# A change to a kernel

A Trainium2 kernel in raw Bass. Each change is traced through the code before it is run; then its result is given, and at the end why.

## The inputs

From the reference program:

~~~python
kernel_name = 'mk_adaln_ffn_d1_seqx_r4_bf0c65'
~~~

The reference program's inputs, by name, type and shape:

~~~text
x: float32 [32, 64, 1024]
cond_128: float32 [32, 128]
fside_S_0: float32 [64]
L0_cond_weight: float32 [64, 16, 9]
L0_cond_c_weight: float32 [64, 128]
L0_ffn_A_w: float32 [512, 1024]
L0_ffn_B_w: float32 [1024, 512]
L0_ffn_Wq_w: float32 [16, 1024]
L0_ffn_keys: float32 [64, 16]
~~~

## The kernel

This version passes the check below. Parts that the changes do not touch are left out, as marked.

~~~python
from contextlib import ExitStack
import concourse.bass as bass
from concourse import mybir
ALU = mybir.AluOpType
ACT = mybir.ActivationFunctionType
F32 = mybir.dt.float32
F32R = mybir.dt.float32r
P = 128
TAKEN = -float(2**127)
SCALING = 2.0
NT = 16
TW = 5
TS = 4
FP = 4
NP = (NT - 2 - FP) // 2
TB = 3
LD = FP + 2 * NP
NN = 8
NG = 4
TG = NT // NG
NH = NN // 2
CI = 16
R = 8
LB = 128
NM = LB + 1
LK = LB // 2
L = 1024
J = 512
RD = 16
JQ = J + RD
HB = JQ // 2
E = 64
RANK = 8
JC = J // P
D = 128
SMALL_CW, SMALL_C, SMALL_B, SMALL_K, SMALL_KH, SMALL_M = 0, 64, 96, 100, 164, 228
SMALL = 229
def adaln_ffn(nc, x_blocks, x_rows, conv_w, a_wq, b_w, small, out):
    with ExitStack() as ctx:
        def sb(name, shape, dt=F32):
            return ctx.enter_context(nc.sbuf_tensor(name, shape, dt))
        def ps(name, shape):
            return ctx.enter_context(nc.psum_tensor(name, shape, F32))
        def sem(name):
            return ctx.enter_context(nc.semaphore(name))
        XB, XN = 3, 4
        XE, XO = NN * (LK + 1), NN * LK
        XS, XG = XE + XO, NH * NM
        XW = XS + XO
# ... lines 50 to 103 left out
        z_dram = nc.dram_tensor("z_dram", (2, 4, 32, 4, P), F32, kind="Internal").ap()
# ... lines 105 to 203 left out
        STEPS = 7
        A_DVE = (5, 7)
        A_POOL = 6
        A_ACT = tuple(r for r in range(R) if r not in A_DVE and r != A_POOL)
        def a_hi_done(r):
            if r == A_POOL:
                return s_ahp, 1
            return (s_ahd, A_DVE.index(r) + 1) if r in A_DVE else (s_ahi, A_ACT.index(r) + 1)
        def x_split_count(t, half=1):
            return 2 * t + half + 1 if t < 2 else t + 3
        BP = 4
        def w_lo_done(g):
            return (s_wlop, 1) if g == 1 else (s_wlo, max(g, 1))
        def b_lo_done(c):
            return (s_blo, c) if c else (s_blop, BP)
        def x_lo_done(t, half=1):
            return s_xlo, x_split_count(t, half)
        def x_come(t):
            if t >= TW:
                return s_xe[t % 2], 16 * ((t - TW) // 2 + 1)
            return s_xb[t % XB], 16 * (t // XB + (t % XB == 2))
        def x_slot(t):
            return x_blk[:, t % 2 * XW:(t % 2 + 1) * XW] if t >= TW else x_blk[:, t % XB * XS:(t % XB + 1) * XS]
        def w_src(g):
            return w_raw[:, g] if g < 2 else w_late[:, g - 2]
        def out_count(t, k):
            return 2 * (t if t < FP else t - 2 * NP) + k + 1
        def zt_first(t):
            return 4 * (t % 2)
        def zt_of(tile):
            return zt_raw[tile % 2].rearrange("j tb c tl -> j c tb tl")
        def zt_half(tile, half):
            return a_raw[:, tile % 2, 0:J].rearrange("j (tb x) -> j tb x", tb=4)[:, :, 64 * half:64 * half + 64]
        def zt_at(zt, first, count):
            return zt[:, first:first + count].rearrange("j b c (tb tl) -> j (b c) tb tl", tb=4)
        def sums_at(s):
            return z_sums[:, s].rearrange("j tb (c tl) -> j c tb tl", c=JC)
        def pair_banks(m):
            if m == NP - 1:
                return p_conv[:, 0, :], p_conv[:, 1, :], p_conv[:, 2, :], p_t[:]
            return p_out[:, 0, :], p_out[:, 1, :], p_conv[:, 2, :], p_t[:]
        def rows_come(t):
            return s_xn[t % XN], 16 * (t // XN + 1)
        def x_part(x, t, half):
            if t == 0:
                return x[:, half * XG:(half + 1) * XG]
            if t == 1:
                return x[:, XE:XS] if half else x[:, 0:XE]
            return x[:, 0:XS] if t < TW else x[:, 0:3 * XO]
        def x_raw(t, half):
            return x_part(x_slot(t) if t < TW else x_slot(t)[:, NN:], t, half)
        def rows_done(t, ab=1):
            if t == 0:
                return s_hc, ab + 1
            return (s_hc, t + 2) if t < TW else (s_conv, 2 * t + ab + 1)
        def conv_rows(t, half=1):
            if t == 0 and half:
                return p_conv[:, 2, :].rearrange("q (ab kn) -> q ab kn", ab=2)
            return p_out[:] if t == 1 else p_conv[:, 0:2, 0:256] if t == 0 else p_conv[:, 0:2, :]
        def z_bank(t, k):
            return (p_out if t == 1 else p_z)[:, k, :]
        def u_bank(pair):
            return p_z[:, 1 - pair, :]
        def scores_at(t):
            return z_bank(t, 0)[:, HB:HB + (2 if t >= TS else 1) * E]
        def parts(t):
            if t == NT - 1:
                return ((p_out[:, 0, :], 0, 512), (p_out[:, 1, 0:256], 512, 768), (p_z[:, 0, 0:256], 768, 1024))
            return ((p_out[:, 0, :], 0, 512), (p_out[:, 1, :], 512, 1024))
        @block.sync
        def _(sp):
            def load_blocks(t):
                if t >= TW:
                    last = max(t - 2, TW - 1)
                    sp.wait_ge(s_xhi, x_split_count(last))
                    sp.wait_ge(*x_lo_done(last))
                elif t >= XB:
                    sp.wait_ge(s_xhi, x_split_count(t - XB))
                    sp.wait_ge(*x_lo_done(t - XB))
                sp.dma_start(x_slot(t)[:, 0:XS], x_blocks[t]).then_inc(x_come(t)[0], 16)
            def load_rows(t):
                if t >= XN:
                    sp.wait_ge(s_st[t % XN], 32 * (t // XN))
                else:
                    sp.wait_ge(*b_lo_done(t))
                sp.dma_start(x_nat[:, t % XN, :], x_rows[t]).then_inc(s_xn[t % XN], 16)
            def store(t, k):
                _, lo, hi = parts(t)[k]
                sp.wait_ge(s_added, out_count(t, k))
                sp.dma_start(out[t][:, lo:hi], x_nat[:, t % XN, lo:hi]).then_inc(s_st[t % XN], 16)
            def store_half(m, row, col, s):
                t, cols = FP + 2 * m + row, slice(col * J, (col + 1) * J)
                sp.wait_ge(s, m + 1)
                sp.dma_start(out[t][:, cols], x_nat[:, t % XN, cols]).then_inc(s_st[t % XN], 16)
            def load_b(k, rows, half):
                sp.dma_start(b_sums[(0, 1, 2, 1)[k]], b_w[:, 2 * rows:2 * rows + 2, half * J:(half + 1) * J]).then_inc(s_bt[k], 16)
# ... lines 300 to 313 left out
            def z_out(t):
                sp.wait_ge(s_zt, t + 1)
                if t >= 2:
                    sp.wait_ge(s_zi, 16 * (t - 1))
                for tb in range(4):
                    sp.dma_start(z_dram[t % 2, :, :, tb, :].rearrange("q jl x -> jl q x"),
                                 z_t[32 * tb:32 * tb + 32].rearrange("p (q x) -> p q x", q=4)).then_inc(s_zo, 16)
            def z_in(t):
                sp.wait_ge(s_zo, 64 * (t + 1))
                if 2 <= t < FP + 2:
                    sp.wait_ge(s_ztlo, t - 1)
                elif t >= FP + 2:
                    m = (t - FP - 2) // 2
                    sp.wait_ge(s_zsum, 3 * m + 3)
# ... lines 328 to 350 left out
            for i in range(3, NT):
# ... lines 352 to 355 left out
                if i <= FP + 1:
                    store(i - 3, 1)
                elif i >= FP + 4 and i % 2 == 0:
                    store_half(m, 0, 0, s_c11)
                elif i >= FP + 5:
                    store_half(m - 1, 1, 0, s_c21)
                if i == NT - 1:
# ... lines 363 to 368 left out
                if i <= FP + 1:
                    store(i - 2, 0)
                elif i == FP + 2:
                    store(FP - 1, 1)
                elif i % 2 == 0:
                    store_half(m, 0, 1, s_c12)
                    store_half(m, 1, 1, s_c22)
                if i <= FP:
                    load_rows(i + 1)
                elif FP + 3 <= i < NT - 1 and i % 2:
                    load_rows(i - 1)
                    load_rows(i)
            store_half(NP - 1, 0, 0, s_c11)
            store_half(NP - 1, 0, 1, s_c12)
            store_half(NP - 1, 1, 1, s_c22)
            store(NT - 2, 0)
            store_half(NP - 1, 1, 0, s_c21)
            store(NT - 2, 1)
            for k in range(len(parts(NT - 1))):
# ... lines 388 to 405 left out
            def split_w(g):
                pool.wait_ge(s_whi, g + 1)
                nc.gpsimd.tensor_tensor(w_lo[:, g % 2], w_raw[:, g], w_hi[:, g % 2].bitcast(F32), ALU.subtract).then_inc(s_wlop, 1)
            def split_b(c, piece):
                cols = slice(piece * L // BP, (piece + 1) * L // BP)
                pool.wait_ge(s_bhi, c + 1)
                nc.gpsimd.tensor_tensor(b_lo[:, c, cols], b_raw[:, c, cols], b_hi[:, c, cols].bitcast(F32),
                                        ALU.subtract).then_inc(s_blop, 1)
# ... lines 414 to 417 left out
        def _(act):
            def high(dst, src, s):
                nc.scalar.activation(dst, src, ACT.Copy).then_inc(s, 1)
            def split_w(g):
                act.wait_ge(s_w[g], 16)
                if g >= 2:
                    act.wait_ge(s_conv, 2 * TG * (g - 1))
                high(w_hi[:, g % 2], w_src(g), s_whi)
            def split_x(t, half=1):
                if t < 2:
                    act.wait_ge((s_x0, s_x1)[t][half], 16)
                else:
                    act.wait_ge(*x_come(t))
                if t >= 2:
                    act.wait_ge(s_conv, 2 * (t - 1))
                if t >= TW:
                    act.wait_ge(s_xd, 2 * (t - TW + 1))
                high(x_part(x_hi[:, t % 2], t, half), x_raw(t, half), s_xhi)
            def sum_w(g):
                act.wait_ge(s_ws, g)
                if g >= 2:
                    act.wait_ge(s_conv, 2 * TG * (g - 1))
                high(ws_hi[:, g % 2], ws_raw[:], s_wshi)
# ... lines 441 to 454 left out
            def add_u_shared(t):
# ... lines 456 to 465 left out
                last.then_inc(s_cu, 1)
            def split_h(t):
                act.wait_ge(s_tr, 2 * (t + 1))
                if t >= 2:
                    act.wait_ge(s_z, t - 1)
                high(h_hi[:, t % 2], h_t[:], s_hhi)
            def split_a(r):
                act.wait_ge(s_a[r], 16)
                high(a_hi[:, r, :], a_raw[:, r, :], s_ahi)
            def split_b(c):
                act.wait_ge(s_b[c], 16)
                high(b_hi[:, c, :], b_raw[:, c, :], s_bhi)
            def split_z(t):
                if t == LD:
                    act.wait_ge(s_p2, NP)
                elif t == LD + 1:
                    act.wait_ge(s_p3, NP)
                elif t >= 2:
                    act.wait_ge(s_out, out_count(t - 2, 1))
                act.wait_ge(s_zi, 16 * (t + 1))
                high(zt_at(zt_hi, zt_first(t), 2), zt_of(t), s_zthi)
            def split_z1(m):
                if m:
                    act.wait_ge(s_p2, m)
                else:
                    act.wait_ge(s_out, out_count(FP - 2, 1))
                act.wait_ge(s_zi, 16 * (FP + 2 * m + 1))
                high(zt_at(zt_hi, 0, 2), zt_of(FP + 2 * m), s_z1hi)
            def split_z12(m):
                if m:
                    act.wait_ge(s_p6, m)
                act.wait_ge(s_zsum, 3 * m + 2)
                high(zt_at(zt_hi, 2, 2), sums_at(1), s_z12hi)
            def split_z34(m):
                if m:
                    act.wait_ge(s_p3, m)
                else:
                    act.wait_ge(s_out, out_count(FP - 1, 1))
                act.wait_ge(s_zsum, 3 * m + 3)
                high(zt_at(zt_hi, 4, 2), sums_at(0), s_z34hi)
            def split_z22(m):
                if m:
                    act.wait_ge(s_p4, m)
                act.wait_ge(s_zi, 16 * (FP + 2 * m + 2))
                high(zt_at(zt_hi, 6, 1), zt_of(FP + 2 * m + 1)[:, 2:4], s_z22hi)
            def split_bt(k):
                act.wait_ge(s_btsum, k + 1)
                high(bt_hi[:, k], b_sums[(0, 0, 1, 0)[k]], s_bthi)
            def copy_xy(m):
                x, y, _, _ = pair_banks(m)
                act.wait_ge(s_p1, m + 1)
                if m == 0:
                    act.wait_ge(s_added, out_count(FP - 1, 1))
                elif m < NP - 1:
                    act.wait_ge(s_c12, m)
                high(y, x, s_xy)
            def copy_yz(m):
                _, y, _, z = pair_banks(m)
                act.wait_ge(s_p6, m + 1)
                if m:
                    act.wait_ge(s_c21, m)
                high(z, y, s_yz)
            def copy_zx(m):
                x, _, _, z = pair_banks(m)
                act.wait_ge(s_p7, m + 1)
                act.wait_ge(s_c11, m + 1)
                high(x, z, s_zx)
            def take_q(i):
                act.wait_ge(s_zq, i + 1)
                if i == 0:
                    act.wait_ge(s_qz, 1)
                if 1 <= i < TS:
                    act.wait_ge(s_qtp, i)
                if i > TS:
                    act.wait_ge(s_qd, i - TS)
                query = z_bank(i, 1)[:, J - HB:HB]
                if i < TS:
                    high(q_w[:, 0:RD], query, s_q)
                else:
                    high(q_s[:].rearrange("t (k d) -> t k d", k=2), query.unsqueeze(1).to_broadcast([P, 2, RD]), s_q)
            def copy_q(i):
                act.wait_ge(s_qtp, i + 1)
                high(q_f[:], p_conv[:, 2, 0:P], s_qt)
            def split_q(i):
                act.wait_ge(s_qd, i - TS + 1)
                high(q_hi[:], q_x[:], s_qhi)
            def spread_q(i):
                act.wait_ge(s_qlo, i - TS + 1)
                act.wait_ge(s_scp, i)
                if i == TS:
                    act.wait_ge(s_qtz, 1)
                for b in range(4):
                    block = slice(32 * b, 32 * b + 32)
                    last = nc.scalar.activation(q_t[block, block], q_c[block, :], ACT.Copy)
                last.then_inc(s_qsp, 1)
            def split_keys():
                act.wait_ge(s_keys, 16)
                high(k_r[:, 0:E], sm[:, SMALL_K:SMALL_K + E], s_khi)
                high(k_hi[:], sm[:, SMALL_KH:SMALL_KH + E], s_khi)
            def exp(i):
                act.wait_ge(s_nm, i + 1)
                nc.scalar.activation(e_all[:], sc[:], ACT.Exp, bias=neg_max[:]).then_inc(s_e, 1)
            act.dma_start(sm[:, 0:SMALL_KH], small[:, 0:SMALL_KH]).then_inc(s_small, 16)
            split_w(0)
            split_x(0, 0)
            split_x(0, 1)
            split_x(1, 0)
            split_x(1, 1)
            add_u(0, 0)
            add_u(0, 1)
            split_x(2)
            split_h(0)
            for r in A_ACT:
                split_a(r)
            add_u(1)
            split_x(3)
            add_u(2)
            take_q(0)
            split_h(1)
            copy_q(0)
            add_u(3)
            exp(0)
            split_h(2)
            split_x(4)
            split_keys()
            take_q(1)
            split_w(1)
            copy_q(1)
            split_b(0)
            split_b(1)
            take_q(2)
            exp(1)
            copy_q(2)
            split_h(3)
            split_z(0)
            split_b(2)
            split_b(3)
            add_u(4)
            exp(2)
            sum_w(1)
            split_x(5)
            take_q(3)
            split_z(1)
            split_h(4)
            for i in range(3, NT):
                m = (i - FP - 3) // 2
                if i > 3:
                    take_q(i)
                if i < TS:
                    copy_q(i)
                else:
                    split_q(i)
                    spread_q(i)
                if i + 2 < NT:
                    add_u_shared(i + 2)
                exp(i)
                if i >= FP + 4 and i % 2 == 0:
                    copy_zx(m)
                if FP + 3 <= i < NT - 1 and i % 2:
                    copy_xy(m)
                if i == NT - 2:
                    copy_xy(NP - 1)
                if i <= FP:
                    split_z(i - 1)
                if i == FP + 1:
                    split_z1(0)
                if i >= FP + 2 and i % 2 == 0:
                    split_z12((i - FP - 2) // 2)
                if FP + 3 <= i < NT - 1 and i % 2:
                    split_z34(m)
                    split_z22(m)
                if i + 3 < NT:
                    split_x(i + 3)
                if i in (5, 7):
                    split_w(i // 2)
                    sum_w(i // 2)
                if i + 2 < NT:
                    split_h(i + 2)
                if TB <= i < TB + 4:
                    split_bt(i - TB)
                if FP + 3 <= i < NT - 1 and i % 2:
                    split_z1(m + 1)
                    copy_yz(m)
                if i == NT - 2:
                    split_z34(NP - 1)
                    split_z22(NP - 1)
            copy_yz(NP - 1)
            split_z(NT - 2)
            copy_zx(NP - 1)
            split_z(NT - 1)
        @block.tensor
        def _(pe):
            def direct(t, half, ab, k, first, last):
                w, x = ((w_hi, x_hi), (w_hi, x_lo), (w_lo, x_hi))[k]
                blocks = x[:, t % 2, half * XG:(half + 1) * XG] if t == 0 else x[:, t % 2, 0:XS]
                samples = NH if t == 0 else NN
                even, odd = blocks[:, 0:samples * (LK + 1)], blocks[:, samples * (LK + 1):]
                for s, part in enumerate((odd, even[:, samples:]) if ab else (even[:, 0:samples * LK], odd)):
                    mm = nc.tensor.matmul(conv_rows(t, half)[:, ab, :], w[:, t // TG % 2, s, :], part,
                                          start=first and s == 0, stop=last and s == 1)
                return mm
            def products_u(pair):
                pe.wait_ge(s_cw, pair + 1)
                for g in (2 * pair, 2 * pair + 1):
                    mm = nc.tensor.matmul(u_bank(pair)[:, g % 2 * P:g % 2 * P + SMALL_KH - SMALL_C], cw[:, g].rearrange("d r c -> d (r c)"),
                                          sm[:, SMALL_C:SMALL_KH], start=True, stop=True)
                mm.then_inc(s_up, 1)
            def conv_first():
                pe.wait_ge(s_whi, 1)
                pe.wait_ge(s_xhi, 1)
                for ab in range(2):
                    direct(0, 0, ab, 0, True, False)
                pe.wait_ge(*x_lo_done(0, 0))
                for ab in range(2):
                    direct(0, 0, ab, 1, False, False)
                pe.wait_ge(s_wlo, 1)
                for ab in range(2):
                    mm = direct(0, 0, ab, 2, False, True)
                mm.then_inc(s_conv, 1)
                pe.wait_ge(s_xhi, 2)
                for ab in range(2):
                    direct(0, 1, ab, 0, True, False)
                    direct(0, 1, ab, 2, False, False)
                    pe.wait_ge(*x_lo_done(0, 1))
                    mm = direct(0, 1, ab, 1, False, True)
                mm.then_inc(s_conv, 1)
            def conv_direct(t, ks):
                if 0 in ks:
                    pe.wait_ge(s_xhi, x_split_count(t))
                    if t == TG:
                        pe.wait_ge(s_whi, 2)
                    if t == 2:
                        pe.wait_ge(*rows_done(0, 0))
                    if t > 2:
                        pe.wait_ge(*rows_done(t - 1))
                for k in ks:
                    if k == 1:
                        pe.wait_ge(*x_lo_done(t))
                    if k == 2 and t == TG:
                        pe.wait_ge(*w_lo_done(1))
                    for ab in range(2):
                        mm = direct(t, 0, ab, k, k == 0, k == 1)
                        if k == 1:
                            mm.then_inc(s_conv, 1)
            def conv_products(t, dst, ws, part, onto):
                for k, (w, x) in enumerate(((ws[0], x_hi), (ws[1], x_hi), (ws[0], x_lo))):
                    if x is x_lo:
                        pe.wait_ge(*x_lo_done(t))
                    mm = nc.tensor.matmul(dst, w, x[:, t % 2, part * XO:(part + 1) * XO], start=k == 0 and not onto,
                                          stop=k == 2, skip_group_check=onto)
                return mm
            def conv_sum(t):
                g = t // TG
                if t == TW or t % TG == 0:
                    pe.wait_ge(s_wshi, g)
                    pe.wait_ge(s_wslo, g)
                    pe.wait_ge(s_whi, g + 1)
                    pe.wait_ge(*w_lo_done(g))
                pe.wait_ge(s_xhi, x_split_count(t))
                if t == TW:
                    pe.wait_ge(*rows_done(t - 1))
                else:
                    pe.wait_ge(s_tr, 2 * t)
                conv_products(t, p_conv[:, 1, :], (ws_hi[:, g % 2, :], ws_lo[:, g % 2, :]), 1, False).then_inc(s_cs, 1)
            def conv_pair(t):
                g = t // TG
                pe.wait_ge(s_cu, t - TW + 1)
                for ab in range(2):
                    conv_products(t, p_conv[:, ab, :], (w_hi[:, g % 2, ab, :], w_lo[:, g % 2, ab, :]),
                                  2 * (1 - ab), True).then_inc(s_conv, 1)
            def conv(t):
                conv_direct(t, (0, 2, 1))
            def z_product(t, k, banks, chunks):
                if chunks[0] == 0:
                    if k == 0 and 1 in banks:
                        pe.wait_ge(s_hhi, t + 1)
                        if t == 0:
                            pe.wait_ge(s_u, 2)
                        if t == 1:
                            pe.wait_ge(*rows_done(1))
                        if t == 2:
                            pe.wait_ge(s_zg, 2)
                        if t >= 3:
                            pe.wait_ge(s_zg, 2 * t - 1)
                    if k == 0 and 1 not in banks and t >= 3:
                        pe.wait_ge(s_zg, 2 * t)
                    if k == 1 and 1 in banks:
                        pe.wait_ge(s_hlo, t + 1)
                h, a = ((h_hi, a_hi), (h_lo, a_hi), (h_hi, a_lo))[k]
                for r in chunks:
                    if t == 0 and k == 0:
                        pe.wait_ge(*a_hi_done(r))
                    if t == 0 and k == 2:
                        pe.wait_ge(s_alo, r + 1)
                    for b in banks:
                        mm = nc.tensor.matmul(z_bank(t, b)[:, 0:HB], h[:, t % 2, r, :], a[:, r, b * HB:(b + 1) * HB],
                                              start=k == 0 and r == 0, stop=k == 2 and r == R - 1)
                        if k == 2 and r == R - 1:
                            mm.then_inc(s_zq if b else s_z, 1)
            def turn_q(i):
                pe.wait_ge(s_q, i + 1)
                if i == 0:
                    pe.wait_ge(s_ident, 1)
                    pe.wait_ge(s_u, 1)
                if i >= 1:
                    pe.wait_ge(s_qt, i)
                nc.tensor.transpose(p_conv[:, 2, 0:P], q_w[:], ident[:]).then_inc(s_qtp, 1)
            def scores(i):
                if i < TS:
                    pe.wait_ge(s_qt, i + 1)
                else:
                    pe.wait_ge(s_qsp, i - TS + 1)
                if i == TS:
                    pe.wait_ge(s_klo, 1)
                queries, keys = (q_t[:], k_r[:]) if i >= TS else (q_f[:], sm[:, SMALL_K:SMALL_K + E])
                nc.tensor.matmul(scores_at(i), queries, keys, start=True, stop=True).then_inc(s_scp, 1)
            def out_high(t, k):
                dst, start, stop = parts(t)[k]
                cols = slice(start, stop)
                if k == 0:
                    pe.wait_ge(s_zthi, out_count(t, 1) // 2)
                    pe.wait_ge(s_ztlo, out_count(t, 1) // 2)
                if t == LD:
                    pe.wait_ge((s_c22, s_c12)[k], NP - 1)
                elif k < 2 and t >= 1:
                    pe.wait_ge(s_added, out_count(t - 1, k))
                if t == 0:
                    pe.wait_ge(s_zg, 4)
                for c in range(JC):
                    if t == 0 and k == 0:
                        pe.wait_ge(s_bhi, c + 1)
                    block = zt_first(t) + c // 2
                    nc.tensor.matmul(dst, zt_hi[:, block, c % 2, :], b_hi[:, c, cols], start=c == 0, stop=False)
                    nc.tensor.matmul(dst, zt_lo[:, block, c % 2, :], b_hi[:, c, cols], start=False, stop=False)
            def out_low(t, k):
                dst, start, stop = parts(t)[k]
                for c in range(JC):
                    if t == 0 and k == 0:
                        pe.wait_ge(*b_lo_done(c))
                    mm = nc.tensor.matmul(dst, zt_hi[:, zt_first(t) + c // 2, c % 2, :], b_lo[:, c, start:stop], start=False, stop=c == JC - 1)
                mm.then_inc(s_out, 1)
            def out_part(t, k):
                out_high(t, k)
                out_low(t, k)
            def b_part(rows, half):
                at = slice(2 * rows, 2 * rows + 2), slice(half * J, (half + 1) * J)
                return b_hi[:, at[0], at[1]], b_lo[:, at[0], at[1]]
            def b_sum(k, m):
                if m == 0:
                    pe.wait_ge(s_bthi, k + 1)
                    pe.wait_ge(s_btlo, k + 1)
                return bt_hi[:, k], bt_lo[:, k]
            def product(dst, block, part, onto):
                high, low = part
                for c in range(2):
                    nc.tensor.matmul(dst, zt_hi[:, block, c, :], high[:, c, :], start=c == 0 and not onto, stop=False,
                                     skip_group_check=onto)
                    nc.tensor.matmul(dst, zt_lo[:, block, c, :], high[:, c, :], start=False, stop=False, skip_group_check=onto)
                for c in range(2):
                    mm = nc.tensor.matmul(dst, zt_hi[:, block, c, :], low[:, c, :], start=False, stop=c == 1, skip_group_check=onto)
                return mm
            def product_1(m):
                pe.wait_ge(s_z1hi, m + 1)
                pe.wait_ge(s_z1lo, m + 1)
                if m == 0:
                    pe.wait_ge(s_added, out_count(FP - 1, 0))
                elif m < NP - 1:
                    pe.wait_ge(s_c22, m)
                else:
                    pe.wait_ge(s_tr, 2 * NT)
                product(pair_banks(m)[0], 0, b_part(0, 0), False).then_inc(s_p1, 1)
            def product_5(m):
                pe.wait_ge(s_z12hi, m + 1)
                pe.wait_ge(s_z12lo, m + 1)
                if m:
                    pe.wait_ge(s_vadd, m)
                product(pair_banks(m)[2], 2, b_sum(0, m), False).then_inc(s_p5, 1)
            def product_2(m):
                pe.wait_ge(s_xy, m + 1)
                product(pair_banks(m)[0], 1, b_part(1, 0), True).then_inc(s_p2, 1)
            def product_6(m):
                if m == NP - 1:
                    pe.wait_ge(s_z12hi, m + 1)
                    pe.wait_ge(s_z12lo, m + 1)
                pe.wait_ge(s_xy, m + 1)
                product(pair_banks(m)[1], 3, b_sum(1, m), True).then_inc(s_p6, 1)
            def product_7(m):
                pe.wait_ge(s_z34hi, m + 1)
                pe.wait_ge(s_z34lo, m + 1)
                pe.wait_ge(s_yz, m + 1)
                product(pair_banks(m)[3], 4, b_sum(2, m), True).then_inc(s_p7, 1)
            def product_3(m):
                product(pair_banks(m)[1], 5, b_part(1, 1), True).then_inc(s_p3, 1)
            def product_4(m):
                pe.wait_ge(s_z22hi, m + 1)
                pe.wait_ge(s_z22lo, m + 1)
                pe.wait_ge(s_zx, m + 1)
                product(pair_banks(m)[3], 6, b_sum(3, m), True).then_inc(s_p4, 1)
# ... lines 864 to 875 left out
            conv_direct(3, (0,))
            turn_q(0)
            conv_direct(3, (2, 1))
            scores(0)
            for k in range(3):
                z_product(1, k, (1, 0), range(R))
            z_product(2, 0, (1,), range(R))
            turn_q(1)
            z_product(2, 1, (1,), range(R))
            scores(1)
            z_product(2, 2, (1,), range(R))
            z_product(2, 0, (0,), range(R))
            z_product(2, 1, (0,), range(R // 2))
            turn_q(2)
            z_product(2, 1, (0,), range(R // 2, R))
            z_product(2, 2, (0,), range(R))
# ... lines 892 to 897 left out
            for i in range(3, NT):
                m = (i - FP - 3) // 2
                for k in range(3):
                    z_product(i, k, (1,), range(R))
                if TS <= i < NT - 2:
                    conv_sum(i + 2)
                z_product(i, 0, (0,), range(R))
                z_product(i, 1, (0,), range(R))
                if i < TS:
                    turn_q(i)
                z_product(i, 2, (0,), range(R))
                if i < TS:
                    conv_sum(i + 2)
                scores(i)
                if i <= FP:
                    out_part(i - 2, 0)
                    conv_pair(i + 2)
                    out_part(i - 2, 1)
                elif i <= FP + 2:
                    out_part(FP - 1, i - FP - 1)
                    conv_pair(i + 2)
                elif i == NT - 2:
                    product_7(m)
                    product_3(m)
                    product_1(NP - 1)
                    product_4(m)
                elif i == NT - 1:
                    product_6(m)
                    product_5(m)
# ... lines 927 to 930 left out
                    product_4(m)
                elif i % 2:
                    product_1(m)
                    product_5(m)
# ... lines 935 to 947 left out
        def _(dve):
            def low(dst, src, hi, s):
                nc.vector.tensor_tensor(dst, src, hi.bitcast(F32), ALU.subtract).then_inc(s, 1)
            def split_w(g):
                dve.wait_ge(s_whi, g + 1)
                low(w_lo[:, g % 2], w_src(g), w_hi[:, g % 2], s_wlo)
            def split_x(t, half=1):
                dve.wait_ge(s_xhi, x_split_count(t, half))
                low(x_part(x_lo[:, t % 2], t, half), x_raw(t, half), x_part(x_hi[:, t % 2], t, half), s_xlo)
            def sum_w(g):
                dve.wait_ge(s_w[g], 16)
                nc.vector.tensor_tensor(ws_raw[:], w_src(g)[:, 0], w_src(g)[:, 1], ALU.add).then_inc(s_ws, 1)
            def split_ws(g):
                dve.wait_ge(s_wshi, g)
                low(ws_lo[:, g % 2], ws_raw[:], ws_hi[:, g % 2], s_wslo)
            def differ(t, ab):
                if ab == 0:
                    dve.wait_ge(*x_come(t))
                else:
                    dve.wait_ge(s_xd, 2 * (t - TW) + 1)
                blocks = x_slot(t)
                nc.vector.tensor_tensor(blocks[:, NN:XE] if ab else blocks[:, XS:XW], blocks[:, ab * NN:ab * NN + XO],
                                        blocks[:, XE:XS], ALU.subtract).then_inc(s_xd, 1)
            def turn_h(t, part):
                h_rows = h_t[:].rearrange("l k (n c) -> l n k c", n=NN)
                dve.wait_ge(*rows_done(t, part))
                if t >= 1 and part == 0:
                    dve.wait_ge(s_hhi, t)
                    dve.wait_ge(s_hlo, t)
                if t == 0:
                    half = slice(part * NH, (part + 1) * NH)
                    dst, src = h_rows[:, half], h_c[:, 0, half, :].rearrange("q n (k c) -> q n k c", c=CI)
                else:
                    dst = h_rows[:, :, part * R // 2:(part + 1) * R // 2, :]
                    if t < TW:
                        src = h_c[:, t % 2, :, part * LK:(part + 1) * LK].rearrange("q n (k c) -> q n k c", c=CI)
                    else:
                        src = p_conv[:, part].rearrange("q (k c n) -> q n k c", n=NN, c=CI)
                nc.vector.transpose(dst, src).then_inc(s_tr, 1)
            def split_h(t):
                dve.wait_ge(s_hhi, t + 1)
                low(h_lo[:, t % 2], h_t[:], h_hi[:, t % 2], s_hlo)
            def split_a(r):
                dve.wait_ge(*a_hi_done(r))
                low(a_lo[:, r, :], a_raw[:, r, :], a_hi[:, r, :], s_alo)
            def round_a(r):
                dve.wait_ge(s_a[r], 16)
                nc.vector.tensor_copy(a_hi[:, r, :], a_raw[:, r, :]).then_inc(s_ahd, 1)
            def split_b(c):
                dve.wait_ge(s_bhi, c + 1)
                low(b_lo[:, c, :], b_raw[:, c, :], b_hi[:, c, :], s_blo)
            def split_z(t):
                dve.wait_ge(s_zthi, out_count(t, 1) // 2)
                low(zt_at(zt_lo, zt_first(t), 2), zt_of(t), zt_at(zt_hi, zt_first(t), 2), s_ztlo)
            def split_z1(m):
                dve.wait_ge(s_z1hi, m + 1)
                low(zt_at(zt_lo, 0, 2), zt_of(FP + 2 * m), zt_at(zt_hi, 0, 2), s_z1lo)
            def split_z12(m):
                dve.wait_ge(s_z12hi, m + 1)
                low(zt_at(zt_lo, 2, 2), sums_at(1), zt_at(zt_hi, 2, 2), s_z12lo)
            def split_z34(m):
                dve.wait_ge(s_z34hi, m + 1)
                low(zt_at(zt_lo, 4, 2), sums_at(0), zt_at(zt_hi, 4, 2), s_z34lo)
            def split_z22(m):
                dve.wait_ge(s_z22hi, m + 1)
                low(zt_at(zt_lo, 6, 1), zt_of(FP + 2 * m + 1)[:, 2:4], zt_at(zt_hi, 6, 1), s_z22lo)
            def sum_z31(m):
                a = FP + 2 * m
                dve.wait_ge(s_zi, 16 * (a + 2))
                step = JQ + 64
                ends = a_raw[:].rearrange("j r x -> j (r x)")[:, 0:2 * step].rearrange("j (s x) -> j s x", s=2)
                ends = ends[:, :, 0:J].rearrange("j s (tb x) -> j s tb x", tb=4)[:, :, :, 0:64]
                nc.vector.tensor_tensor(z_sums[:, :, :, 0:64], ends, zt_half(a + 1, 0).unsqueeze(1).to_broadcast([P, 2, 4, 64]),
                                        ALU.subtract).then_inc(s_zsum, 1)
            def sum_z2(m):
                dve.wait_ge(s_zsum, 3 * m + 1)
                nc.vector.scalar_tensor_tensor(out=z_sums[:, 1, :, 64:P], in0=zt_half(FP + 2 * m, 0), scalar=-1.0,
                                               in1=z_sums[:, 1, :, 0:64], op0=ALU.mult, op1=ALU.subtract).then_inc(s_zsum, 1)
            def sum_z4(m):
                dve.wait_ge(s_zsum, 3 * m + 2)
                nc.vector.scalar_tensor_tensor(out=z_sums[:, 0, :, 64:P], in0=zt_half(FP + 2 * m, 1), scalar=-1.0,
                                               in1=z_sums[:, 1, :, 64:P], op0=ALU.mult, op1=ALU.subtract).then_inc(s_zsum, 1)
            def sum_b(k):
                dst, other = ((0, 1), (0, 2), (1, 2), (0, 1))[k]
                for load in ((0, 1), (2,), (), (3,))[k]:
                    dve.wait_ge(s_bt[load], 16)
                nc.vector.tensor_tensor(b_sums[dst], b_sums[dst], b_sums[other], ALU.add).then_inc(s_btsum, 1)
            def split_bt(k):
                dve.wait_ge(s_bthi, k + 1)
                low(bt_lo[:, k], b_sums[(0, 0, 1, 0)[k]], bt_hi[:, k], s_btlo)
            def split_keys():
                dve.wait_ge(s_khi, 2)
                low(k_r[:, E:2 * E], sm[:, SMALL_KH:SMALL_KH + E], k_hi[:], s_klo)
            def turn_q(i):
                dve.wait_ge(s_q, i + 1)
                nc.vector.transpose(q_x[:], q_s[:]).then_inc(s_qd, 1)
            def split_q(i):
                dve.wait_ge(s_qhi, i - TS + 1)
                dve.wait_ge(s_scp, i)
                nc.vector.scalar_tensor_tensor(out=q_c[:], in0=q_hi[:].bitcast(F32), scalar=sm[:, SMALL_M:SMALL_M + 1],
                                               in1=q_x[:], op0=ALU.mult, op1=ALU.add).then_inc(s_qlo, 1)
            def copy_scores(i):
                dve.wait_ge(s_scp, i + 1)
                scored = scores_at(i)
                if i < TS:
                    nc.vector.tensor_copy(sc[:], scored).then_inc(s_dve, 1)
                else:
                    nc.vector.tensor_reduce(sc[:], scored.rearrange("t (k e) -> t e k", k=2), axis=mybir.AxisListType.X,
                                            op=ALU.add).then_inc(s_dve, 1)
            def step(i, n):
                dve.wait_ge(s_dve, STEPS * i + n)
            def step_alone(i, n):
                step(i, n)
                dve.sem_inc(s_alone, 1)
            def top_first(i):
                step_alone(i, 1)
                nc.vector.max(top_a[:], sc[:]).then_inc(s_dve, 1)
            def take_first(i):
                step(i, 2)
                nc.vector.tensor_scalar(neg_max[:], top_a[:, 0:1], -1.0, None, ALU.mult).then_inc(s_nm, 1)
                nc.vector.match_replace(sc_a[:], top_a[:], sc[:], TAKEN).then_inc(s_dve, 1)
            def top_second(i):
                step_alone(i, 3)
                nc.vector.max(top_b[:], sc_a[:]).then_inc(s_dve, 1)
            def take_second(i):
                step_alone(i, 4)
                nc.vector.match_replace(sc_b[:], top_b[:], sc_a[:], TAKEN).then_inc(s_dve, 1)
            def weigh(i):
                step(i, 5)
                dve.wait_ge(s_e, i + 1)
                nc.vector.scalar_tensor_tensor(out=e_top[:], in0=sc_b[:], scalar=TAKEN, in1=e_all[:],
                                               op0=ALU.is_equal, op1=ALU.mult, accum_out=e_sum[:]).then_inc(s_dve, 1)
            def invert(i):
                step(i, 6)
                nc.vector.reciprocal(e_inv[:], e_sum[:]).then_inc(s_dve, 1)
            def gate(i):
                step(i, 7)
                dve.wait_ge(s_z, i + 1)
                for k, lo, hi in ((1, HB, J), (0, 0, HB)):
                    es = slice(lo // RANK, hi // RANK)
                    nc.vector.scalar_tensor_tensor(
                        out=z_g[:, lo:hi].rearrange("t (e k) -> t e k", k=RANK),
                        in0=z_bank(i, k)[:, 0:hi - lo].rearrange("t (e k) -> t e k", k=RANK), scalar=e_inv[:, 0:1],
                        in1=e_top[:, es].unsqueeze(2).to_broadcast([P, es.stop - es.start, RANK]),
                        op0=ALU.mult, op1=ALU.mult).then_inc(s_zg, 1)
            def turn_z(i):
                dve.wait_ge(s_zg, 2 * (i + 1))
                if i >= 1:
                    dve.wait_ge(s_zo, 64 * i)
                nc.vector.transpose(z_t.rearrange("p (q c tl) -> p c q tl", q=4, c=JC),
                                    z_g[:].rearrange("p (c q jl) -> p c q jl", c=JC, q=4)).then_inc(s_zt, 1)
            def add(t, k):
                src, lo, hi = parts(t)[k]
                dve.wait_ge(s_out, out_count(t, k))
                if k == 0:
                    dve.wait_ge(*rows_come(t))
                nc.vector.scalar_tensor_tensor(out=x_nat[:, t % XN, lo:hi], in0=src, scalar=SCALING,
                                               in1=x_nat[:, t % XN, lo:hi], op0=ALU.mult, op1=ALU.add).then_inc(s_added, 1)
            def add_5(m):
                a, cols = FP + 2 * m, slice(J, 2 * J)
                dve.wait_ge(s_p5, m + 1)
                dve.wait_ge(*rows_come(a))
                dve.wait_ge(*rows_come(a + 1))
                both = x_nat[:, a % XN:a % XN + 2, cols]
                nc.vector.scalar_tensor_tensor(out=both, in0=pair_banks(m)[2].unsqueeze(1).to_broadcast([P, 2, J]), scalar=-SCALING,
                                               in1=both, op0=ALU.mult, op1=ALU.add).then_inc(s_vadd, 1)
            def add_half(m, row, col, bank, scale, s):
                rows = x_nat[:, (FP + 2 * m + row) % XN, col * J:(col + 1) * J]
                nc.vector.scalar_tensor_tensor(out=rows, in0=pair_banks(m)[bank], scalar=scale, in1=rows,
                                               op0=ALU.mult, op1=ALU.add).then_inc(s, 1)
            def add_11(m):
                dve.wait_ge(s_p2, m + 1)
                add_half(m, 0, 0, 0, SCALING, s_c11)
            def add_12(m):
                dve.wait_ge(s_vadd, m + 1)
                dve.wait_ge(s_p3, m + 1)
                add_half(m, 0, 1, 1, -SCALING, s_c12)
            def add_22(m):
                dve.wait_ge(s_vadd, m + 1)
                dve.wait_ge(s_zx, m + 1)
                add_half(m, 1, 1, 0, -SCALING, s_c22)
            def add_21(m):
                dve.wait_ge(s_p4, m + 1)
                add_half(m, 1, 0, 3, SCALING, s_c21)
            def add_bias(pair):
                gs = slice(2 * pair, 2 * pair + 2)
                dve.wait_ge(s_up, pair + 1)
                nc.vector.tensor_tensor(u[:, gs], u_bank(pair)[:, 0:2 * P].rearrange("c (g n) -> c g n", n=P)[:, :, 0:32],
                                        sm[:, SMALL_B + 2 * pair:SMALL_B + 2 * pair + 2].unsqueeze(2).to_broadcast([P, 2, 32]),
                                        ALU.add).then_inc(s_u, 1)
            dve.wait_ge(s_small, 16)
            nc.vector.tensor_copy(cw[:, 0:2], sm[:, SMALL_CW:SMALL_CW + 2 * CI].rearrange("d (g c) -> d g c", c=CI)
                                  .unsqueeze(2).to_broadcast([P, 2, R, CI])).then_inc(s_cw, 1)
            split_x(0, 0)
            split_w(0)
            add_bias(0)
            split_x(0, 1)
            split_x(1, 0)
            split_x(1, 1)
            add_bias(1)
            turn_h(0, 0)
            turn_h(0, 1)
            split_x(2)
            split_h(0)
            split_a(0)
            round_a(5)
            split_a(1)
            round_a(7)
            for r in range(2, R):
                split_a(r)
            turn_h(1, 0)
            turn_h(1, 1)
            split_x(3)
            split_h(1)
            turn_h(2, 0)
            copy_scores(0)
            top_first(0)
            turn_h(2, 1)
            take_first(0)
            top_second(0)
            take_second(0)
            weigh(0)
            invert(0)
            gate(0)
            turn_z(0)
            split_h(2)
            split_x(4)
            turn_h(3, 0)
            turn_h(3, 1)
            copy_scores(1)
            top_first(1)
            take_first(1)
            top_second(1)
            split_b(1)
            take_second(1)
            weigh(1)
            invert(1)
            gate(1)
            turn_z(1)
            split_z(0)
            split_h(3)
            copy_scores(2)
            top_first(2)
            split_b(2)
            take_first(2)
            top_second(2)
            split_b(3)
            take_second(2)
            weigh(2)
            invert(2)
            gate(2)
            sum_w(1)
            differ(5, 0)
            differ(5, 1)
            split_ws(1)
            turn_z(2)
            turn_h(4, 0)
            turn_h(4, 1)
            split_x(5)
            split_z(1)
            add(0, 0)
            split_h(4)
            for i in range(3, NT):
                m = (i - FP - 3) // 2
                if i + 3 < NT:
                    differ(i + 3, 0)
                copy_scores(i)
                top_first(i)
                if i + 3 < NT:
                    differ(i + 3, 1)
                take_first(i)
                if i <= FP + 1:
                    add(i - 3, 1)
                if FP + 5 <= i < NT - 1 and i % 2:
                    add_21(m - 1)
                top_second(i)
                take_second(i)
                weigh(i)
                invert(i)
                gate(i)
                turn_z(i)
                if i + 2 < NT:
                    turn_h(i + 2, 0)
                    turn_h(i + 2, 1)
                if i <= FP:
                    split_z(i - 1)
                if i == 3:
                    split_keys()
                if i in (5, 7):
                    split_w(i // 2)
                    split_ws(i // 2)
                if i <= FP + 1:
                    add(i - 2, 0)
                if i == FP + 1:
                    split_z1(0)
                if TB <= i < TB + 4:
                    sum_b(i - TB)
                if i == FP + 2:
                    sum_z31(0)
                    add(FP - 1, 1)
                    sum_z2(0)
                    sum_z4(0)
                elif i >= FP + 4 and i % 2 == 0:
                    sum_z31(m + 1)
                    add_12(m)
                    sum_z2(m + 1)
                    add_22(m)
                    sum_z4(m + 1)
                elif FP + 3 <= i < NT - 1:
                    add_5(m)
                    split_z34(m)
                    split_z22(m)
                    add_11(m)
                if i >= FP + 2 and i % 2 == 0:
                    split_z12((i - FP - 2) // 2)
                if i + 3 < NT:
                    split_x(i + 3)
                if i in (4, 6):
                    sum_w(i // 2)
                if i == NT - 2:
                    split_z34(NP - 1)
                if TS <= i + 1 < NT:
                    turn_q(i + 1)
                if i < NT - 3:
                    split_h(i + 2)
                if TS <= i + 1 < NT:
                    split_q(i + 1)
                if i == NT - 3:
                    split_h(i + 2)
                if TB <= i < TB + 4:
                    split_bt(i - TB)
                if FP + 3 <= i < NT - 1 and i % 2:
                    split_z1(m + 1)
                if i == NT - 2:
                    split_z22(NP - 1)
                    add_21(NP - 2)
            add_5(NP - 1)
            add_11(NP - 1)
            split_z(NT - 2)
            add_12(NP - 1)
            add_22(NP - 1)
            split_z(NT - 1)
            add(NT - 2, 0)
            add_21(NP - 1)
            add(NT - 2, 1)
            add(NT - 1, 0)
            add(NT - 1, 1)
            add(NT - 1, 2)
def laid_out(x, cond, bias, conv_w, cond_w, A_w, B_w, Wq_w, keys):
    import numpy as np
    padded = np.zeros((32, 64, R * NM), np.float32)
    padded[:, :, 4:4 + L] = x
    blocks = padded.reshape(32 // NN, NN, NG, CI, NM, R).transpose(2, 0, 3, 5, 1, 4).reshape(NT, P, NN, NM)
    def by_kind(b):
        b = np.moveaxis(b, -1, -2)
        return np.concatenate([b[..., 0::2, :].reshape(*b.shape[:-2], -1), b[..., 1::2, :].reshape(*b.shape[:-2], -1)], axis=-1)
    halves = by_kind(blocks[:1].reshape(1, P, 2, NH, NM)).reshape(1, P, -1)
    x_blocks = np.concatenate([halves, by_kind(blocks[1:])], axis=0)
    x_rows = x.reshape(32 // NN, NN, NG, CI, L).transpose(2, 0, 1, 3, 4).reshape(NT, P, L)
    w = np.zeros((CI, R, NG, 2, 4, 2, CI), np.float32)
    taps = conv_w.reshape(NG, CI, CI, 9)
    for s in range(2):
        for p in range(R):
            for r in range(R):
                k = R * s + p - r
                if 0 <= k <= 8:
                    w[:, p, :, s, r % 4, r // 4, :] = taps[..., k].transpose(2, 0, 1)
    w = w.reshape(P, NG, 2, P)
    def chunked(m):
        return m.reshape(-1, 2, 32, 2, 2, 4).transpose(5, 2, 3, 1, 4, 0).reshape(P, R, -1)
    a = np.concatenate([chunked(A_w), chunked(Wq_w)], axis=2)
    b = B_w.T.reshape(JC, P, L).transpose(1, 0, 2)
    small = np.zeros((P, SMALL), np.float32)
    small[:, SMALL_CW:SMALL_CW + 64] = cond_w.T
    small[:, SMALL_C:SMALL_C + 32] = cond.T
    small[:, SMALL_B:SMALL_B + NG] = np.tile(bias.reshape(NG, CI).T, (R, 1))
    small[:, SMALL_K:SMALL_K + E] = np.tile(keys.T, (P // RD, 1))
    for row in range(0, P, 2 * RD):
        small[row:row + RD, SMALL_KH:SMALL_KH + E] = keys.T
        small[row + RD:row + 2 * RD, SMALL_M] = -1.0
    return {"x_blocks": x_blocks, "x_rows": x_rows, "conv_w": w, "a_wq": a, "b_w": b, "small": small}
_INS = ["x", "cond_128", "fside_S_0", "L0_cond_weight", "L0_cond_c_weight", "L0_ffn_A_w", "L0_ffn_B_w",
        "L0_ffn_Wq_w", "L0_ffn_keys"]
def kernel(**inputs):
    import numpy as np
    import concourse.bacc as bacc
    from concourse.bass_utils import run_bass_kernel_spmd
    nc = bacc.Bacc("TRN2", target_bir_lowering=False, num_devices=1, dynamic_dma_scratch_size=1024)
    arrays, args = {}, []
    for name, a in laid_out(*(np.asarray(inputs[n]) for n in _INS)).items():
        a = np.ascontiguousarray(a)
        arrays[f"in_{name}"] = a
        args.append(nc.dram_tensor(f"in_{name}", a.shape, mybir.dt.from_np(a.dtype), kind="ExternalInput").ap())
    args.append(nc.dram_tensor("out_dram", (NT, P, L), F32, kind="ExternalOutput").ap())
    adaln_ffn(nc, *args)
    r = run_bass_kernel_spmd(nc, [arrays], core_ids=[0])
    rows = r.results[0]["out_dram"].reshape(NG, 32 // NN, NN, CI, L)
    return np.ascontiguousarray(rows.transpose(1, 2, 0, 3, 4).reshape(32, 64, L))
~~~

## The check

Each version is built for the chip and then run in the instruction-level simulator with its race detector on. The run must end, and the outputs must be finite and agree with the reference within bounds. A version can fail by a data race, a semaphore race, a deadlock, NaN or inf, wrong values, a read of memory that it has not written, or a refusal by the build. The simulator fills memory that was never written with NaN and refuses most reads of bytes that still belong to an earlier tile.

## Change 1, to the kernel above

~~~diff
--- before.py
+++ after.py
@@ -625,22 +625,22 @@
                     copy_xy(m)
                 if i == NT - 2:
                     copy_xy(NP - 1)
+                if i + 3 < NT:
+                    split_x(i + 3)
                 if i <= FP:
                     split_z(i - 1)
                 if i == FP + 1:
                     split_z1(0)
-                if i >= FP + 2 and i % 2 == 0:
-                    split_z12((i - FP - 2) // 2)
-                if FP + 3 <= i < NT - 1 and i % 2:
-                    split_z34(m)
-                    split_z22(m)
-                if i + 3 < NT:
-                    split_x(i + 3)
                 if i in (5, 7):
                     split_w(i // 2)
                     sum_w(i // 2)
                 if i + 2 < NT:
                     split_h(i + 2)
+                if FP + 3 <= i < NT - 1 and i % 2:
+                    split_z34(m)
+                    split_z22(m)
+                if i >= FP + 2 and i % 2 == 0:
+                    split_z12((i - FP - 2) // 2)
                 if TB <= i < TB + 4:
                     split_bt(i - TB)
                 if FP + 3 <= i < NT - 1 and i % 2:
@@ -1226,6 +1226,8 @@
                 invert(i)
                 gate(i)
                 turn_z(i)
+                if i + 3 < NT:
+                    split_x(i + 3)
                 if i + 2 < NT:
                     turn_h(i + 2, 0)
                     turn_h(i + 2, 1)
@@ -1242,45 +1244,46 @@
                     split_z1(0)
                 if TB <= i < TB + 4:
                     sum_b(i - TB)
+                if FP + 3 <= i < NT - 1 and i % 2:
+                    add_5(m)
+                    split_z34(m)
+                    split_z22(m)
+                    add_11(m)
                 if i == FP + 2:
                     sum_z31(0)
                     add(FP - 1, 1)
                     sum_z2(0)
-                    sum_z4(0)
                 elif i >= FP + 4 and i % 2 == 0:
                     sum_z31(m + 1)
                     add_12(m)
                     sum_z2(m + 1)
+                if i in (4, 6):
+                    sum_w(i // 2)
+                if TS <= i + 1 < NT - 1:
+                    turn_q(i + 1)
+                if i == FP + 2:
+                    sum_z4(0)
+                elif i >= FP + 4 and i % 2 == 0:
                     add_22(m)
                     sum_z4(m + 1)
-                elif FP + 3 <= i < NT - 1:
-                    add_5(m)
-                    split_z34(m)
-                    split_z22(m)
-                    add_11(m)
+                elif i + 2 < NT:
+                    split_h(i + 2)
+                if TS <= i + 1 < NT - 1:
+                    split_q(i + 1)
                 if i >= FP + 2 and i % 2 == 0:
+                    if i + 2 < NT:
+                        split_h(i + 2)
                     split_z12((i - FP - 2) // 2)
-                if i + 3 < NT:
-                    split_x(i + 3)
-                if i in (4, 6):
-                    sum_w(i // 2)
-                if i == NT - 2:
-                    split_z34(NP - 1)
-                if TS <= i + 1 < NT:
-                    turn_q(i + 1)
-                if i < NT - 3:
-                    split_h(i + 2)
-                if TS <= i + 1 < NT:
-                    split_q(i + 1)
-                if i == NT - 3:
-                    split_h(i + 2)
                 if TB <= i < TB + 4:
                     split_bt(i - TB)
                 if FP + 3 <= i < NT - 1 and i % 2:
                     split_z1(m + 1)
                 if i == NT - 2:
+                    split_z34(NP - 1)
                     split_z22(NP - 1)
                     add_21(NP - 2)
+                    turn_q(NT - 1)
+                    split_q(NT - 1)
             add_5(NP - 1)
             add_11(NP - 1)
             split_z(NT - 2)
~~~

### Trace

Step 1, hunks in order.
- ACT loop: `split_x(i + 3)` (x_hi, s_xhi) moves ahead of `split_z`/`split_z1`. `split_z34`/`split_z22`, then `split_z12` (zt_hi blocks 4-6, 2-3), move behind `split_h(i + 2)` (h_hi, s_hhi).
- DVE: `split_x(i + 3)` (x_lo, s_xlo) moves ahead of `turn_h(i + 2, *)` (h_t, s_tr).
- DVE body: `sum_z4` (z_sums[0], s_zsum) and `add_22` (p_out bank 0, x_nat, s_c22) go behind `turn_q(i + 1)` (q_x, s_qd). `sum_w` comes earlier. `split_h` and `split_z12` go later at even i >= 6. At i=14, `turn_q(15)` and `split_q(15)` go to the end.

Step 2, are all calls still made once? NT=16, FP=4, TS=4, NP=5. DVE `split_h(i + 2)`: i=3,4,5 and odd 7..13 use the `elif i + 2 < NT` arm. i=6,8,10,12 use the arm inside `if i >= FP + 2 and i % 2 == 0`. Targets 5..15, each once, rising. `turn_q`: i=3..13 gives 4..14, then 15 at i=14. `sum_z4`: i=6 gives 0, i=8..14 give 1..4; `add_22` gives 0..3 in the loop. Odd 7..13 give `add_5(0..3)`. No count is lost or permuted, so each semaphore keeps its meaning.

Step 3, x buffers. ACT `split_x(t)` waits `s_conv >= 2*(t-1)`, meaning conv(t-2) is complete, and `s_xd >= 2*(t-TW+1)`. For i=3, t=6: 10 and 4; conv(4) and both `differ(6, *)` precede. For i=8, t=11: 20, conv_pair(9) in PE iteration 7. The last trip is i=12, t=15: 28, conv_pair(13) in PE iteration 11. x_lo is overwritten only after s_xhi, hence after the same wait. `differ` output read by DVE `split_x` is covered because s_xhi follows s_xd. No hazard in the data.

Step 4, can DVE `split_x(i + 3)` before `turn_h` close a cycle? It now needs ACT past exp(i) and the pair copies.
Odd i=7: `copy_xy(0)` needs s_p1 >= 1, from product_1(0), the first product of PE iteration 7. That needs scores(7), z1lo 1 (DVE i=5) and s_added. Before it, PE takes conv_sum(9), which waits `s_tr >= 18`, that is turn_h(8) from DVE i=6, and gate(6). None needs turn_h(9).
Even i=8: `copy_zx(0)` needs p7(0) and c11(0). c11 is from DVE i=7; product_7 waits z34lo and yz, both of iteration 7. The exact order in lines 935-947 is left out, but no printed product wait at even i needs turn_h(i+2).
i=13 and above make no `split_x`. The new order is free of a cycle on the printed lines.

Step 5, do the later ACT splits stall? ACT `split_h(i+2)` needs turn_h(i+2), which needs conv_pair(i+2). Might conv_pair stand behind a product needing z34, z22 or z12 of this iteration? Those products wait on the lo parts as well, and DVE issued `turn_h(i+2)` ahead of `split_z34`, `split_z22` and `split_z12` in the version that passed; such a PE order would already have hung there. In the new DVE stream `turn_h` still precedes `add_5` and `split_z34`. ACT at i=7 also does `split_w(3)`, `sum_w(3)`: s_ws 3 is from DVE i=6, and `split_ws(3)` follows on DVE before it waits for z34hi. Fine.

Step 6, `turn_q(i+1)` waits `s_q >= i+2`, from `take_q(i+1)`, which sits in ACT's next iteration. So ACT must finish iteration i without anything that DVE now does after turn_q. Is one of the moved operations needed?
At i=6: ACT `split_z12(0)` waits `s_zsum >= 2`, and `sum_z31(0)`, `sum_z2(0)` give 1 and 2 before turn_q(7). `split_bt(3)` needs s_btsum 4, from `sum_b(3)` earlier.
At i=8: value 5; `sum_z31(1)` gives 4, `sum_z2(1)` gives 5. ACT does not wait for 6 (sum_z4) until `split_z34(1)` at i=9.
At odd i: `split_z34(m)` waits 3m+3, complete in i-1. `split_z1(m+1)` needs p2, `copy_yz(m)` p6 and c21 of m-1; add_21(m-1) is early in DVE's iteration.
The constant that matters is 3m+2, and it is met.

Step 7, PE side of the same wait: `take_q(i+1)` needs z_product(i+1) bank 1, with `s_zg >= 2*(i+1)-1` from gate(i) and s_hlo i+2 from `split_h(i+1)` in DVE i-1. For i=8, h(9) was split at i=7. c22 is awaited only by product_1 of PE iteration i+1, behind scores(i+1); by then ACT has given s_q and DVE runs add_22. z12lo is likewise wanted only by product_5 at i+1. DVE `split_q(i+1)` ahead of `split_h(i+2)` needs s_scp i+1 (scores(i)) and s_qhi, neither from h(i+2).

Step 8, SP. `store_half(m, 1, 1, s_c22)` and z_in, with `s_zsum >= 3m+3`, now wait longer. Loads for differ(i+3) must have been issued before DVE iteration i gets beyond its first call, so split_x is not behind them. z_in is partly left out, as is where conv_w group 3 is loaded; `sum_w(3)` at i=6 now stands ahead of `sum_z4(0)`. The printed lines show no link between that load and zsum 3, and the verdict does not rest on one.

Step 9, i=14. ACT: copy_zx(3), copy_xy(4), split_z12(4) (zsum 14), split_z34(4) (p3 4, zsum 15), split_z22(4) (p4 4, zi 224), then take_q(15). DVE: sum_z31(4), add_12(3), sum_z2(4), add_22(3), sum_z4(4), split_z12(4), split_z34(4), split_z22(4), add_21(3), turn_q(15). PE: product_7(3), product_3(3), product_1(4) with s_tr 32 from i=13, product_4(3). Everything is supplied in iteration 14; take_q(15) needs s_qd 11, given by turn_q(14).

Step 10, same-engine reads on DVE. The Trainium skill on the Vector engine warns that the drain does not make a read after write safe. turn_q(15) next to split_q(15): q_x is guarded by s_qhi, which follows s_qd. split_z34 after sum_z4: z34hi follows zsum 15. split_z12: z12hi follows zsum 14. sum_z4 waits 3m+2 itself. z_sums being rewritten by `sum_z31(m+1)` at i+1: DVE `split_z34(m)` had waited for ACT's read. h_lo: s_hhi follows `s_z >= t-1`. Each has a wait.

Step 11, PSUM. add_22 reads p_out bank 0 later; copy_zx wrote it (s_zx waited) and product_1(m+1) waits `s_c22 >= m+1`. For out tile 14, `s_c22`/`s_c12` at 4 cover pair 3; pair 4 uses p_conv banks. Access stays ordered per bank.

Step 12, weighing. No race or lost wait turned up. The riskiest change is DVE `split_x` before `turn_h`, together with `sum_z4` behind `turn_q`; `act.wait_ge(s_zsum, 3 * m + 2)` closes the latter, and product_1 being free of turn_h(i+2) closes the former. The residue is hidden SP and PE order. The forecast is a pass.

Verdict before the run: it passes the check (chance of passing: 88 in 100).

### Result

The version passed the check. It also gave the right result on a Trainium2 chip.

## Why change 1 passed

A near version deadlocked:

~~~text
DeadlockException: Deadlock detected!
simulate(): machine quiescent with 9 timeline(s) still parked — deadlock:
  Core 0: ACT waits for DVE, DVE waits for ACT.
  Core 0: ACT is stuck at I-986 (Activation, kernel.py:420): s_zsum (Sem127) is 14 and must be >= 15. DVE I-3532 (TensorScalarPtr, kernel.py:1028) would add 1, but comes 3 instructions after I-3527, where DVE is stuck.
  Core 0: DVE is stuck at I-3527 (StreamTranspose, kernel.py:1043): s_q (Sem195) is 15 and must be >= 16. ACT I-992 (Activation, kernel.py:420) would add 1, but comes 4 instructions after I-986, where ACT is stuck.
[cut]
~~~

From that version to this one:

~~~diff
--- before.py
+++ after.py
@@ -1260,5 +1260,5 @@
                 if i in (4, 6):
                     sum_w(i // 2)
-                if TS <= i + 1 < NT:
+                if TS <= i + 1 < NT - 1:
                     turn_q(i + 1)
                 if i == FP + 2:
@@ -1269,5 +1269,5 @@
                 elif i + 2 < NT:
                     split_h(i + 2)
-                if TS <= i + 1 < NT:
+                if TS <= i + 1 < NT - 1:
                     split_q(i + 1)
                 if i >= FP + 2 and i % 2 == 0:
@@ -1275,6 +1275,4 @@
                         split_h(i + 2)
                     split_z12((i - FP - 2) // 2)
-                if i == NT - 2:
-                    split_z34(NP - 1)
                 if TB <= i < TB + 4:
                     split_bt(i - TB)
@@ -1282,6 +1280,9 @@
                     split_z1(m + 1)
                 if i == NT - 2:
+                    split_z34(NP - 1)
                     split_z22(NP - 1)
                     add_21(NP - 2)
+                    turn_q(NT - 1)
+                    split_q(NT - 1)
             add_5(NP - 1)
             add_11(NP - 1)
~~~

The easiest place to break is the tail trip, i=14. ACT runs `split_z34(NP - 1)`, which waits `s_zsum >= 3 * m + 3` = 15, before `take_q(15)`, the increment that brings `s_q` to 16. DVE must therefore reach `sum_z4(4)` before it waits in `turn_q(15)`. The rule is from the code and the message: two in-order streams must not each wait for an increment that stands behind the other's blocked wait.

The near version ran `turn_q(i + 1)` for 15 too, ahead of `add_22(3)` and `sum_z4(4)`. Its message shows the cycle: ACT I-986 needs `s_zsum` 15 but has 14, and DVE I-3532 would add it behind I-3527. DVE I-3527, the transpose, needs `s_q` 16 but has 15, and ACT I-992 would add it behind I-986. The bound `i + 1 < NT - 1` and the late `turn_q(NT - 1)`, `split_q(NT - 1)` remove it.

Earlier even trips are safe: ACT asks only for 3m+2, given by `sum_z2` before `turn_q`, and leaves `split_z34` to the next, odd trip. In the kernel before the change, `turn_q(15)` stood after `sum_z4(4)`.

The trace in hindsight. The forecast was right. Step 9 decided it, with `turn_q(15)` last on DVE and zsum 15 supplied first; step 6 settled the earlier trips.

Step 7 is false twice. "c22 is awaited only by product_1": `out_high(LD, 0)` and `store_half(m, 1, 1, s_c22)` wait on it too, and `product_1(4)` waits `s_tr` instead. "z12lo is likewise wanted only by product_5": `product_6(4)` waits it as well.

Steps 4, 5 and 8 leaned on left-out PE and SP lines; the passing run settles those doubts for deadlock.

To carry over. When a wait is moved earlier in an unrolled loop over in-order engines, check the last trip separately: if the partner engine there also runs work that normally falls in the next trip, list what it waits for before the awaited increment.
